# A change to a kernel

A Trainium2 kernel in raw Bass. Each change is traced through the code before it is run; then its result is given, and at the end why.

## The reference

~~~python
import numpy as np
import jax
import jax.numpy as jnp
def _softmax(x, axis=-1):
    return jax.nn.softmax(x, axis=axis)
def _gelu(x):
    return jax.nn.gelu(x, approximate=True)
def _silu(x):
    return jax.nn.silu(x)
def _sigmoid(x):
    return jax.nn.sigmoid(x)
def _layernorm(x, axis=-1, eps=1e-05):
    m = jnp.mean(x, axis=axis, keepdims=True)
    v = jnp.var(x, axis=axis, keepdims=True)
    return (x - m) / jnp.sqrt(v + eps)
def _scatter_add(tgt, idx, src, axis=0):
    return tgt.at[idx].add(src)
def _segment_sum(src, seg, n):
    return jax.ops.segment_sum(src, seg, n)
kernel_name = 'mk_adj_preln_d1_adj_r2_28c775'
def setup_inputs(seed: int=0):
    np.random.seed(seed)
    _w = jnp.asarray
    def _rec_inputs():
        import jax
        import jax.numpy as jnp
        _gk = jax.random.key(seed)
        x = -0.000929 + 1 * jax.random.normal(jax.random.fold_in(_gk, 1), (8192, 128), jnp.float32)
        _a = jax.random.bernoulli(jax.random.fold_in(_gk, 2), 0.000976562, (8192, 8192))
        _af = _a.astype(jnp.float32)
        adj = _af
        return (x, adj)
    x, adj = _rec_inputs()
    def _L0_gnn_setup():
        import jax, jax.numpy as jnp
        import numpy as np
        N, D = (4096, 128)
        EDGE_PROB = 0.005
        COS_EPS = 1e-08
        key = jax.random.key(seed)
        kx, ka = jax.random.split(key)
        x = jax.random.normal(kx, (N, D), dtype=jnp.float32)
        adj = (jax.random.uniform(ka, (N, N)) < EDGE_PROB).astype(jnp.float32)
        return {'t': jnp.float32(0.0), 'x': x, 'adj': adj, 'alpha': jnp.float32(0.5), 'beta': jnp.float32(1.0)}
    _L0_gnn_all = _L0_gnn_setup()
    _L0_gnn_in = {k: v for k, v in _L0_gnn_all.items() if k in ('t', 'alpha', 'beta')}
    del _L0_gnn_all
    return {'x': x, 'adj': adj, 'L0_gnn_t': _L0_gnn_in['t'], 'L0_gnn_alpha': _L0_gnn_in['alpha'], 'L0_gnn_beta': _L0_gnn_in['beta']}
def reference(x, adj, L0_gnn_t, L0_gnn_alpha, L0_gnn_beta):
    import jax
    import jax.numpy as jnp
    def _L0_gnn_ref(t, x, adj, alpha, beta):
        import jax, jax.numpy as jnp
        import numpy as np
        N, D = (4096, 128)
        EDGE_PROB = 0.005
        COS_EPS = 1e-08
        deg = jnp.clip(adj.sum(axis=1), 1.0)
        dis = deg ** (-0.5)
        adj_norm = dis[:, None] * adj * dis[None, :]
        diffusion = adj_norm @ x - x
        norms = jnp.maximum(jnp.linalg.norm(x, axis=-1), COS_EPS)
        sim = x @ x.T / (norms[:, None] * norms[None, :])
        attn = jax.nn.softmax(beta * sim * adj, axis=1)
        attn = jax.lax.stop_gradient(attn)
        return diffusion + jax.nn.sigmoid(alpha) * (attn @ x - x)
    h = jnp.maximum(_layernorm(x, axis=-1), 0.0)
    x = x + _L0_gnn_ref(L0_gnn_t, h, adj, L0_gnn_alpha, L0_gnn_beta)
    return x
_drawn_inputs = setup_inputs
def setup_inputs(seed=0):
    import zlib
    import numpy as np
    out = dict(_drawn_inputs(seed))
    spreads = {}
    factors = {}
    for name, (base, spread) in spreads.items():
        noise = np.random.default_rng([zlib.crc32(name.encode()), seed]).standard_normal(out[name].shape)
        drawn = base * np.exp(spread * noise) if base else spread * noise
        out[name] = jnp.asarray(drawn.astype(out[name].dtype))
    for name, factor in factors.items():
        out[name] = (out[name] * factor).astype(out[name].dtype)
    return out
~~~

## The kernel

This version passes the check below. Parts that the changes do not touch are left out, as marked.

~~~python
import numpy as np
import concourse.bass as bass
from concourse import mybir
P = 128
LN_EPS = 1e-5
COS_EPS = 1e-8
LN_SCALE = 14 * 0.6931471805599453
def gnn_block_kernel(nc, x, adj, alpha, beta, out):
    fp32 = mybir.dt.float32
    fp16 = mybir.dt.float16
    bf16 = mybir.dt.bfloat16
    fp8 = mybir.dt.float8e4
# ... lines 13 to 15 left out
    AX = mybir.AxisListType
    N = x.shape[0]
    TILES = N // P
    CH, Q, W, C, B = 4, 4, 4, 32, 4
    PT = 8
    PW = PT * P
    HALF = 512
    PANELS = TILES // PT
    UNITS = PANELS * TILES
    CHUNKS = PANELS * CH
    BLOCKS = CHUNKS * W
    GW = 16 * P
    HS = P + 2
# ... lines 29 to 45 stand in the diff
    x_again_v = x.rearrange("(p t r) d -> p r t d", t=PT, r=P)
    out_v = out.rearrange("(p t r) d -> p r t d", t=PT, r=P)
    adj_v = adj.rearrange("(p a c) j -> p c a j", a=32, c=C)
    at_dram = nc.dram_tensor("at_scratch", [CHUNKS, P, 4096], u32).ap()
    h_dram = nc.dram_tensor("h_scratch", [N, P], fp32).ap()
    h_v = h_dram.rearrange("(ch q w c b) d -> ch q c w (b d)", ch=CH, q=Q, w=W, c=C, b=B)
# ... lines 52 to 54 left out
    with ctx:
        def sb(name, shape, dt):
            return ctx.enter_context(nc.sbuf_tensor(name, shape, dt))
        def ps(name, shape, dt):
            return ctx.enter_context(nc.psum_tensor(name, shape, dt))
        def sem(name):
            return ctx.enter_context(nc.semaphore(name))
        arena = sb("arena", [P, 4 * 4096], fp32)
        uT_hi = sb("uT_hi", [P, N], fp16)
# ... lines 64 to 69 left out
        ptmp = sb("ptmp", [P, GW], fp32)
        ident32 = sb("ident32", [P, P], fp32)
        ones32 = sb("ones32", [1, P], fp32)
        same_c = sb("same_c", [P, P], fp32)
        ab_row = sb("ab_row", [1, 2], fp32)
        ab = sb("ab", [P, 2], fp32)
        ebias = sb("ebias", [P, 2], fp32)
        gate = sb("gate", [P, 1], fp32)
        gate_tmp = sb("gate_tmp", [P, 2], fp32)
        neg_1_gate = sb("neg_1_gate", [P, 1], fp32)
        degs = sb("degs", [P, 2 * TILES], fp32)
        dis2 = sb("dis2", [P, 2 * TILES], fp32)
        small = sb("small", [P, 2 * TILES], fp32)
        gz = sb("gz", [P, TILES], fp32)
        mv = sb("mv", [P, TILES, 2], fp32)
# ... lines 85 to 91 stand in the diff
        ssq = sb("ssq", [P, TILES], fp32)
        rnorm = sb("rnorm", [P, TILES], fp32)
        cos_ps = ps("cos_ps", [P, 2, PW], fp32)
        top_ps = ps("top_ps", [P, 4, HALF], fp32)
        ab_ps = top_ps[:, 3, 0:2]
        pairs_ps = top_ps[:, 3, 0:256]
        upper_ps = top_ps[:, 3, 256:512]
# ... lines 99 to 104 stand in the diff
                 for s in range(RS)]
        rows_words = [arena[:, 4096 * (3 - s):4096 * (4 - s)].bitcast(u32).rearrange("p (a l) -> p a l", l=P)
                      for s in range(RS)]
        rows_pairs = [arena[:, 4096 * (3 - s):4096 * (4 - s)].bitcast(mybir.dt.uint16).rearrange("p (r l) -> p r l", l=P)
                      for s in range(RS)]
# ... lines 110 to 120 stand in the diff
        ehi = ustage[:, 0:2048].bitcast(fp16).rearrange("p (s i) -> p s i", s=ES)
        elo = ustage[:, 2048:4096].bitcast(fp16).rearrange("p (s i) -> p s i", s=ES)
        y = [uT_hi[:, :].rearrange("p (s k) -> p s k", k=2 * P), uT_lo[:, :].rearrange("p (s k) -> p s k", k=2 * P)]
        y32 = ptmp[:, :].rearrange("p (g i) -> p g i", g=4)
# ... lines 125 to 127 left out
        slot8 = [s.bitcast(fp8).rearrange("p (w i b) -> p w i b", w=W, b=B) for s in slots]
        slotw = [s.bitcast(u32) for s in slots]
        SL = len(slots)
        hp = ustage[:, 0:2 * PW].rearrange("p (k t d) -> p k t d", k=2, d=P)
        o2 = ptmp[:, :].rearrange("p (k t d) -> p k t d", k=2, d=P)
# ... lines 133 to 140 left out
        x_loaded = [sem(f"x_loaded{g}") for g in range(CH)]
        vec_chain = sem("vec_chain")
        var_ready = sem("var_ready")
        std_ready = sem("std_ready")
        ln_ready = sem("ln_ready")
        relu_done = sem("relu_done")
        hvar_ready = sem("hvar_ready")
        norm_root = sem("norm_root")
        rnorm_ready = sem("rnorm_ready")
        acc_added = sem("acc_added")
        place_ready = sem("place_ready")
        deg_moved = sem("deg_moved")
        deg_in_place = sem("deg_in_place")
# ... lines 154 to 159 stand in the diff
        h_kept = [sem(f"h_kept{g}") for g in range(CH)]
        rows_loaded = [sem(f"rows_loaded{s}") for s in range(RS)]
        rows_summed = sem("rows_summed")
        upper_ready = sem("upper_ready")
# ... lines 164 to 174 left out
        acc_copied = sem("acc_copied")
# ... lines 176 to 189 left out
        def _(sp):
# ... lines 191 to 195 left out
            def keep_h(g):
                sp.wait_ge(relu_done, 16 * (g + 1))
                for q in range(Q):
                    sp.dma_start(h_v[g, q], x_st[C * q:C * (q + 1), 16 * g:16 * (g + 1), :].rearrange("c (w b) d -> c w (b d)", b=B)
                                 ).then_inc(h_kept[g], 16)
# ... lines 201 to 204 left out
            for g in range(2, CH):
                for q in range(Q):
                    load_x(g, q)
            keep_h(0)
            keep_h(1)
            def h_stored(half):
                sp.wait_ge(h_kept[2 * half], 16 * Q)
                sp.wait_ge(h_kept[2 * half + 1], 16 * Q)
            for m in range(BLOCKS):
# ... lines 214 to 221 stand in the diff
                    h_stored(half)
                    for g in range(2):
                        for q in range(Q):
                            sp.dma_start(h_again[half][C * q:C * (q + 1), 16 * g:16 * (g + 1), :].rearrange("c (w b) d -> c w (b d)", b=B),
                                         h_v[2 * half + g, q]).then_inc(h_back[half], 16)
            sp.wait_ge(rows_summed, 8 * CHUNKS)
            for w in range(W):
                sp.wait_ge(at_stored[w], 16 * CHUNKS)
            for k in range(CHUNKS):
                if k == 1:
                    sp.wait_ge(x_done, UNITS)
                elif k == 2:
                    sp.wait_ge(elo_done, UNITS)
                elif k >= 3 and k < SL:
                    sp.wait_ge(y_scaled, 8 * (k - 2))
                if k >= SL:
                    before = k - SL
                    if before % CH == CH - 1:
                        sp.wait_ge(tiles_done, PT // 2 * (before // CH + 1))
                    else:
                        sp.wait_ge(at_used, (CH - 1) * (before // CH) + before % CH + 1)
                sp.dma_start(slotw[k % SL], at_dram[ORDER.index((k // CH, k % CH))]).then_inc(at_loaded[k % SL], 16)
        @block.gpsimd
        def _(pool):
# ... lines 246 to 252 left out
            def load_rows(k, part):
                panel, ch = ORDER[k]
                q, half = part // 2, part % 2
                of = slice(16 * half, 16 * (half + 1))
                pool.dma_start(rows8[k % RS][C * q:C * (q + 1), of, :],
                               adj_v[panel][:, of, 2048 * ch + 512 * q:2048 * ch + 512 * (q + 1)]).then_inc(rows_loaded[k % RS], 16)
            pool.wait_ge(x_loaded[0], 16 * Q)
            for k in range(RS):
                for part in range(8):
                    load_rows(k, part)
            def tail_of_h(four):
                tiles = slice(4 * four, 4 * (four + 1))
                pool.wait_ge(hhi_ready, four // 2 + 1)
                nc.gpsimd.tensor_tensor(hlo[:, tiles, :], x_st[:, tiles, :], h1[:, tiles, 0:P], ALU.subtract).then_inc(hlo_ready, 1)
            for four in range(4):
                tail_of_h(four)
            def rest(n):
                pool.wait_ge(ef_done, n + 1)
                if n >= ES:
# ... lines 272 to 279 stand in the diff
                    tail_of_h(tails[n])
                for k in range(RS, CHUNKS):
                    part = n - first_unit(k)
                    if 0 <= part < 8:
                        if part == 0:
                            pool.wait_ge(rows_summed, 8 * (k - RS + 1))
                            pool.wait_ge(at_ready, W * (k - RS + 1))
                        load_rows(k, part)
        @block.scalar
        def _(act):
            for g in range(2):
                for q in range(2, Q):
                    act.dma_start(x_st[C * q:C * (q + 1), 16 * g:16 * (g + 1), :].rearrange("c (w b) d -> c w (b d)", b=B),
                                  x_v[g, q]).then_inc(x_loaded[g], 16)
            act.wait_ge(ab_copied, 1)
            nc.scalar.activation(gate_tmp[:, 0:1], ab[:, 0:1], ACT.Exp, scale=-1.0).then_inc(alpha_exp, 1)
# ... lines 296 to 307 stand in the diff
            def ssq_root(g):
                of = slice(16 * g, 16 * (g + 1))
                act.wait_ge(hvar_ready, g + 1)
                rough_root(vb[:, of], ssq[:, of]).then_inc(norm_root, 1)
            def head_of_h(hb):
                act.wait_ge(relu_done, 8 * (hb + 1))
                nc.scalar.activation(h1[:, 8 * hb:8 * (hb + 1), 0:P], x_st[:, 8 * hb:8 * (hb + 1), :], ACT.Copy).then_inc(hhi_ready, 1)
            def second_unit_rows():
                act.wait_ge(rnorm_ready, 1)
                for s in range(8, 16):
                    last = nc.scalar.activation(unit[1][:, s - 8, :], x_st[:, s, :], ACT.Copy, scale=rnorm[:, s:s + 1])
                last.then_inc(u1_ready, 1)
            var_root(0)
            relu(0, 0, 16)
            var_root(1)
            ssq_root(0)
            second_unit_rows()
            head_of_h(0)
            head_of_h(1)
            relu(1, 0, 16)
# ... lines 328 to 335 stand in the diff
                    act.wait_ge(u_ready, 2 * groups - 1)
                t0 = panel * PT
                for k, n in ((0, 3), (1, 3), (2, 2)):
# ... lines 339 to 349 stand in the diff
                nc.scalar.activation(ehi[:, n % ES, :], xm[:, n % XS, :], ACT.Exp, bias=ebias[:, 0:1],
                                     scale=ab[:, 1:2]).then_inc(ehi_done, 1)
                if n >= XS:
# ... lines 353 to 368 stand in the diff
            def load_base(panel):
                act.dma_start(hp[:, panel % 2, :, :], h_again_v[panel]).then_inc(base_loaded[panel % 2], 16)
                act.dma_start(o2[:, panel % 2, :, :], x_again_v[panel]).then_inc(base_loaded[panel % 2], 16)
            act.wait_ge(dis_ready, 1)
            for g in range(FOURS):
# ... lines 374 to 377 left out
                for t in range(4):
                    s = g * 4 + t
                    last = nc.scalar.activation(y32[:, g % 4, t * P:(t + 1) * P], h_again[s // 32][:, s % 32, :], ACT.Copy,
# ... lines 381 to 386 left out
            for panel in range(PANELS):
                for half in range(2):
                    act.wait_ge(out_ready, 2 * panel + half + 1)
                    of = slice(4 * half, 4 * (half + 1))
                    act.dma_start(out_v[panel][:, of, :], o2[:, panel % 2, of, :]).then_inc(out_stored[panel % 2], 16)
                if panel + 2 < PANELS:
                    act.wait_ge(out_stored[panel % 2], 16 * 2 * (panel // 2 + 1))
                    load_base(panel + 2)
            for s in range(2):
                act.wait_ge(out_stored[s], 16 * 2 * (PANELS // 2))
        @block.vector
        def _(dve):
            chain = [0]
            def link(ins):
                chain[0] += 1
                ins.then_inc(vec_chain, 1)
                dve.wait_ge(vec_chain, chain[0])
            def refine_root(value, root, tmp, to):
                for step in range(3):
                    link(nc.vector.scalar_tensor_tensor(out=tmp, in0=value, scalar=-0.5, in1=root, op0=ALU.mult, op1=ALU.mult))
                    link(nc.vector.tensor_tensor(tmp, tmp, root, ALU.mult))
                    last = nc.vector.scalar_tensor_tensor(out=root if step < 2 else to, in0=tmp, scalar=1.5, in1=root,
# ... lines 409 to 416 left out
            nc.vector.tensor_copy(same_c[:, 3 * C:4 * C], same_c[:, 0:C]).then_inc(same_ready, 1)
# ... lines 418 to 420 left out
            nc.vector.tensor_scalar(ebias[:, 0:1], ebias[:, 1:2], LN_SCALE, None, ALU.add).then_inc(ab_copied, 1)
# ... lines 422 to 424 left out
            nc.vector.tensor_scalar(neg_1_gate[:, :], gate[:, :], -1.0, -1.0, ALU.mult, ALU.add).then_inc(scalars_ready, 1)
            def stats_of_x(g, first, last):
                dve.wait_ge(x_loaded[g], 16 * Q)
                for s in range(first, last):
                    ins = nc.vector.bn_stats(out=stats[:, s, :], in_=x_st[:, 16 * g + s, :])
                link(ins)
            def mean_var(g):
                for s in range(16):
                    ins = nc.vector.bn_aggr(out=mv[:, 16 * g + s, :], in_=stats[:, s, :])
                return ins
            def early_var(g):
                of = slice(16 * g, 16 * (g + 1))
                link(mean_var(g))
                nc.vector.tensor_scalar(va[:, of], mv[:, of, 1], LN_EPS, None, ALU.add).then_inc(var_ready, 1)
            def early_shift(g):
                of = slice(16 * g, 16 * (g + 1))
                dve.wait_ge(std_ready, g + 1)
                link(refine_root(va[:, of], vb[:, of], vc[:, of], rstd[:, of]))
                nc.vector.scalar_tensor_tensor(out=shift[:, of], in0=mv[:, of, 0], scalar=-1.0, in1=rstd[:, of],
                                               op0=ALU.mult, op1=ALU.mult).then_inc(ln_ready, 1)
            def stats_of_h(g, first, last):
                dve.wait_ge(relu_done, 16 * g + last)
# ... lines 447 to 462 stand in the diff
                refine_root(ssq[:, of], vb[:, of], vc[:, of], rnorm[:, of]).then_inc(rnorm_ready, 1)
            def late_step(value, root, tmp, to, step):
                near = late_ps[:, 0:value.shape[-1]]
                if step == 0:
                    link(nc.vector.tensor_copy(near, root))
                link(nc.vector.scalar_tensor_tensor(out=tmp, in0=value, scalar=-0.5, in1=near, op0=ALU.mult, op1=ALU.mult))
# ... lines 469 to 493 stand in the diff
                    dve.wait_ge(norm_root, g + 1)
                late_step(ssq[:, of], vb[:, of], vc[:, of], rnorm[:, of], step)
            def first_unit_rows():
                dve.wait_ge(rnorm_ready, 1)
                nc.vector.tensor_tensor(unit[0], x_st[:, 0:8, :], rnorm[:, 0:8].unsqueeze(2).to_broadcast([P, 8, P]),
                                        ALU.mult).then_inc(u_ready, 1)
            def late_unit_rows(hb):
# ... lines 501 to 514 stand in the diff
            early_shift(0)
            stats_of_x(1, 0, 16)
# ... lines 517 to 523 stand in the diff
            copy_uT(0, 0)
            copy_uT(1, 1)
            def turn(m):
                k, w = m // W, m % W
                if w == 0:
                    dve.wait_ge(rows_loaded[k % RS], 16 * 8 * (k // RS + 1))
                if m >= W:
                    dve.wait_ge(x_done, B * (m - W + 1))
                    dve.wait_ge(at_stored[w], 16 * k)
                nc.vector.transpose(at_words[:, w, :].rearrange("p (a r) -> p a r", r=32),
                                    rows_words[k % RS][:, :, 32 * w:32 * (w + 1)]).then_inc(at_ready, 1)
            def sum_rows(k, part):
                if part == 0:
                    dve.wait_ge(rows_loaded[k % RS], 16 * 8 * (k // RS + 1))
                of = slice(64 * (k % 4) + 8 * part, 64 * (k % 4) + 8 * (part + 1))
                nc.vector.tensor_reduce(out=pairs_ps[:, of], in_=rows_pairs[k % RS][:, 8 * part:8 * (part + 1), :],
                                        axis=AX.X, op=ALU.add).then_inc(rows_summed, 1)
            def sum_bytes(batch):
                dve.wait_ge(rows_summed, 8 * 4 * (batch + 1))
                link(nc.vector.tensor_scalar(upper_ps, pairs_ps, 1.0 / PAIR, MAGIC - 1.0 / 1024, ALU.mult, ALU.add))
                link(nc.vector.tensor_scalar(upper, upper_ps, MAGIC, 255.0 * EIGHT, ALU.subtract, ALU.mult))
# ... lines 545 to 553 stand in the diff
                    last = nc.vector.tensor_reduce(out=rowsums[:, col:col + 32], in_=part, axis=AX.XY, op=ALU.add)
                last.then_inc(rowsums_ready, 1)
            def make_place():
                spread = ident32[:, :].rearrange("k (c b) -> k b c", b=B)
                for q in range(Q):
                    nc.vector.tensor_copy(place[:, :, q, :], spread).then_inc(place_ready, 1)
            def add_acc(run):
                panel, _, behind = RUNS[run]
                dve.wait_ge(attn_done, 16 * behind)
                dve.wait_ge(acc_copied, panel + 1)
                t0 = panel * PT
                for k, n in ((0, 3), (1, 3), (2, 2)):
                    of = slice(t0 + 3 * k, t0 + 3 * k + n)
                    last = nc.vector.tensor_tensor(asb[:, of, 0:P + 1], top_ps[:, k, 0:n * HS].rearrange("p (t d) -> p t d", d=HS)[:, :, 0:P + 1],
                                                   asb[:, of, 0:P + 1], ALU.add)
                last.then_inc(acc_added, 1)
            def clip_deg():
                dve.wait_ge(deg_done, 1)
                for k in range(4):
                    on = slice(C * k, C * (k + 1))
                    nc.vector.tensor_scalar(degs[on, TILES:2 * TILES], deg_ps[on, :, k],
                                            1.0 / EIGHT, 1.0, ALU.mult, ALU.max).then_inc(deg_ready, 1)
            def move_deg():
                dve.wait_ge(deg_moved, 1)
                for q in range(Q):
                    on = slice(C * q, C * (q + 1))
                    nc.vector.tensor_copy(degs[on, 0:TILES].rearrange("p (ch w b) -> p b ch w", ch=CH, w=W), deg_at[on, q]).then_inc(deg_in_place, 1)
            def masked(n):
                m = n // B
                dve.wait_ge(at_ready, m + 1)
                dve.wait_ge(cos_done, n + 1)
                if n >= XS:
# ... lines 586 to 634 stand in the diff
                    clip_deg()
                if n == UNITS - 3:
                    move_deg()
            dve.wait_ge(deg_root, 1)
            refine_root(degs[:, :], dis2[:, :], small[:, :], dis2[:, :]).then_inc(dis_ready, 1)
            for g in range(FOURS):
# ... lines 641 to 643 left out
                link(nc.vector.tensor_copy(yg[:, :, 0:P], y32g))
                nc.vector.tensor_tensor(yg[:, :, P:2 * P], y32g, yg[:, :, 0:P], ALU.subtract).then_inc(y_ready, 1)
            dve.wait_ge(acc_copied, PANELS)
            link(nc.vector.reciprocal(vc[:, :], asb[:, :, P]))
            link(nc.vector.tensor_scalar(gz[:, :], vc[:, :], gate[:, 0:1], None, ALU.mult))
            for panel in range(PANELS):
                o = o2[:, panel % 2, :, :]
                dve.wait_ge(base_loaded[panel % 2], 16 * 2 * (panel // 2 + 1))
                link(nc.vector.scalar_tensor_tensor(out=o, in0=hp[:, panel % 2, :, :], scalar=neg_1_gate[:, 0:1], in1=o,
                                                    op0=ALU.mult, op1=ALU.add))
                for t in range(PT):
                    u = panel * PT + t
                    last = nc.vector.scalar_tensor_tensor(out=o[:, t, :], in0=asb[:, u, 0:P], scalar=gz[:, u:u + 1],
                                                          in1=o[:, t, :], op0=ALU.mult, op1=ALU.add)
                link(last)
                for bank in range(PT // 2):
                    two = (2 * bank, 2 * bank + 1)
                    dve.wait_ge(tiles_done, PT // 2 * panel + bank + 1)
                    for part in range(2):
                        for t in two:
                            last = nc.vector.scalar_tensor_tensor(out=o[:, t, :], in0=acc2[panel % 2][:, t, part * P:(part + 1) * P],
# ... lines 665 to 672 left out
        def _(pe):
# ... lines 674 to 677 left out
            def transposed(hb, slot):
                if hb == 1:
                    pe.wait_ge(u1_ready, 1)
                else:
                    pe.wait_ge(u_ready, max(hb, 1))
# ... lines 683 to 685 left out
                last.then_inc(uT_done, 1)
            def own(uT, s):
                return uT[:, :].rearrange("d (x y b) -> d x b y", y=P, b=B)[:, s // B, s % B]
            def columns(uT, panel, half):
                ch, q = panel // 2, 2 * (panel % 2) + half
                return uT[:, :].rearrange("d (ch w q z) -> d ch q w z", ch=CH, w=W, q=Q)[:, ch, q]
            def cosines(n):
                panel, ch = ORDER[n // 16]
                s = 16 * ch + n % 16
                if n in AHEAD:
                    pe.wait_ge(x_done, n)
                elif n - 1 in AHEAD:
# ... lines 698 to 704 stand in the diff
                        last = nc.tensor.matmul(cos_ps[:, slot_of(n), q * HALF:(q + 1) * HALF].rearrange("p (w z) -> p w z", w=W),
                                                own(mine, s), columns(src, panel, q),
                                                start=(m == 0), stop=(m == 2), skip_group_check=True)
                last.then_inc(cos_done, 1)
            def degrees():
# ... lines 710 to 716 stand in the diff
                pe.wait_ge(deg_ready, 4)
                for b in range(B):
                    last = nc.tensor.matmul(top_ps[:, 3, 256 + TILES * b:256 + TILES * (b + 1)],
                                            place[:, b].rearrange("k q c -> k (q c)"), degs[:, TILES:2 * TILES],
                                            start=(b == 0), stop=True, skip_group_check=True)
                last.then_inc(deg_moved, 1)
            def sums(n):
                run = RUN_OF[n // 16]
# ... lines 725 to 742 stand in the diff
                    head = ehi[:, n % ES, t * P:(t + 1) * P]
                    tail = elo[:, n % ES, t * P:(t + 1) * P]
                    nc.tensor.matmul(top_ps[:, bank, col:col + P + 1], head, h1[:, s, 0:P + 1],
                                     start=(first and t % 3 == 0), stop=final, skip_group_check=True)
                    nc.tensor.matmul(top_ps[:, bank, col:col + P], head, hlo[:, s, :],
                                     start=False, stop=final, skip_group_check=True)
                    last = nc.tensor.matmul(top_ps[:, bank, col:col + P + 1], tail, h1[:, s, 0:P + 1],
                                            start=False, stop=final, skip_group_check=True)
                last.then_inc(attn_done, 1)
            pe.wait_ge(relu_done, 16)
            for k in range(WARM):
# ... lines 754 to 764 left out
            for k in range(CHUNKS):
                panel, ch = k // CH, k % CH
                if k == 0:
                    pe.wait_ge(x_done, UNITS)
                if panel == 1 and ch == 0:
                    pe.wait_ge(acc_copied, PANELS)
                if panel >= 2 and ch == 0:
                    pe.wait_ge(out_ready, 2 * (panel - 1))
# ... lines 773 to 778 left out
                if ch < CH - 1:
                    for j in range(16):
                        if panel == 0 and j % 4 == 0:
                            pe.wait_ge(y_ready, 4 * ch + j // 4 + 1)
# ... lines 783 to 809 left out
~~~

## The check

Each version is built for the chip and then run in the instruction-level simulator with its race detector on. The run must end, and the outputs must be finite and agree with the reference within bounds. A version can fail by a data race, a semaphore race, a deadlock, NaN or inf, wrong values, a read of memory that it has not written, or a refusal by the build. The simulator fills memory that was never written with NaN and refuses most reads of bytes that still belong to an earlier tile. The race detector takes semaphore waits and drains, with what follows from them, as order. Queue order serves between TensorE's matmuls and transposes, except in the row-tile case below; on another engine it does not order a compute instruction's write after an earlier compute instruction's read, whatever the distance. It also counts as data races, when nothing orders them, two engines on one PSUM bank and 32-partition quadrant, reads included; two matmuls from different row tiles of one tiling mode into one bank and quadrant; and two Pool instructions in which different Q7 cores both read or both write the same 16 partitions, the cores being counted from each operand's start partition. A wait on an engine's compute instruction covers its earlier compute instructions. Most reads of SBUF or PSUM bytes last written under another tensor's name are refused, padding included.

## Change 1, to the kernel above

~~~diff
--- before.py
+++ after.py
@@ -29,17 +29,20 @@
     XS, ES = 2, 4
     HB = TILES // 8
     READY = 2
-    WARM = 40
+    WARM = 24
     LAG = 3
     RS = 3
     EIGHT = 56
     PAIR = 256 * EIGHT
     FOURS = TILES // 4
     MAGIC = 1.5 * 2.0 ** 23
-    AHEAD = {18: 2, 22: 3, 56: 4, 60: 5, 73: 6, 77: 7}
-    ORDER = [(0, 0), (1, 0), (1, 1), (0, 1), (0, 2), (0, 3), (1, 2), (1, 3)] + [(p, ch) for p in range(2, PANELS) for ch in range(CH)]
-    RUNS = [(0, 0, 1), (1, 1, 3), (0, 3, 6), (1, 6, 8)] + [(p, CH * p, CH * (p + 1)) for p in range(2, PANELS)]
+    AHEAD = {22: 2, 30: 3, 66: 4, 78: 5, 98: 6, 106: 7}
+    ORDER = [(0, 0), (1, 0), (1, 1), (2, 1), (2, 0), (0, 1), (0, 2), (0, 3), (1, 2), (1, 3), (2, 2), (2, 3)]
+    ORDER += [(p, ch) for p in range(3, PANELS) for ch in range(CH)]
+    RUNS = [(0, 0, 1), (1, 1, 3), (2, 3, 5), (0, 5, 8), (1, 8, 10), (2, 10, 12)] + [(p, CH * p, CH * (p + 1)) for p in range(3, PANELS)]
+    ADDED = (3, 4, 5)
     RUN_OF = {k: r for r, (p, k0, k1) in enumerate(RUNS) for k in range(k0, k1)}
+    SUM_UNITS = [n for n in range(8, UNITS) if n % B in (0, 3) and n != 72 or n % B == 2 and 142 <= n < 182][:8 * CHUNKS]
     def slot_of(n):
         return (n + sum(1 for m in AHEAD if m <= n)) % 2
     x_v = x.rearrange("(ch q w c b) d -> ch q c w (b d)", ch=CH, q=Q, w=W, c=C, b=B)
@@ -85,7 +88,6 @@
         va = sb("va", [P, TILES], fp32)
         vb = sb("vb", [P, TILES], fp32)
         vc = sb("vc", [P, TILES], fp32)
-        hv = sb("hv", [P, TILES, 2], fp32)
         bits_bias = sb("bits_bias", [P, 1], fp32)
         rstd = sb("rstd", [P, TILES], fp32)
         shift = sb("shift", [P, TILES], fp32)
@@ -99,6 +101,7 @@
         deg_ps = top_ps[:, 3, 0:256].rearrange("p (t k) -> p t k", k=4)
         deg_at = top_ps[:, 3, 256:512].rearrange("p (b ch q w) -> p q b ch w", b=B, ch=CH, q=Q)
         late_ps = top_ps[:, 3, 256:512]
+        hstats = late_ps[:, 64:160].rearrange("p (s k) -> p s k", k=6)
         at_words = arena[:, 0:4096].bitcast(u32).rearrange("p (w i) -> p w i", w=W)
         at8 = arena[:, 0:4096].bitcast(fp8).rearrange("p (w i b) -> p w i b", w=W, b=B)
         rows8 = [arena[:, 4096 * (3 - s):4096 * (4 - s)].bitcast(fp8).rearrange("p (a l) -> p a l", l=HALF)
@@ -110,11 +113,11 @@
         x_st = asb[:, :, :].rearrange("p s d -> p (s d)")[:, P:P + N].rearrange("p (s d) -> p s d", d=P)
         unit = [xe[:, PW * hb:PW * (hb + 1)] for hb in range(READY)] + [ptmp[:, PW:2 * PW]] * (HB - READY)
         unit = [u.rearrange("p (s d) -> p s d", d=P) for u in unit]
-        rowsums = ptmp[:, 0:320]
-        upper = ptmp[:, 320:576]
-        bytesums = ptmp[:, 576:832]
-        stats = ptmp[:, 832:928].rearrange("p (s k) -> p s k", k=6)
-        hstats = ptmp[:, 928:1024].rearrange("p (s k) -> p s k", k=6)
+        rowsums = ptmp[:, 0:384]
+        upper = ptmp[:, 384:640]
+        bytesums = ptmp[:, 640:896]
+        stats = ptmp[:, 896:992].rearrange("p (s k) -> p s k", k=6)
+        hmeans = ptmp[:, 992:1024].rearrange("p (s k) -> p s k", k=2)
         place = ptmp[:, 1024:1536].rearrange("k (b q c) -> k b q c", b=B, q=Q)
         xm = xe[:, 0:2 * PW].rearrange("p (s i) -> p s i", s=XS)
         ef = xe[:, 2 * PW:4 * PW].rearrange("p (s i) -> p s i", s=XS)
@@ -154,6 +157,7 @@
         u_ready = sem("u_ready")
         u1_ready = sem("u1_ready")
         uT_done = sem("uT_done")
+        uT_hi_copied = sem("uT_hi_copied")
         uT_copied = sem("uT_copied")
         hhi_ready = sem("hhi_ready")
         hlo_ready = sem("hlo_ready")
@@ -214,8 +218,8 @@
                 w = m % W
                 sp.wait_ge(at_ready, m + 1)
                 sp.dma_start(at_dram[m // W, :, 1024 * w:1024 * (w + 1)], at_words[:, w, :]).then_inc(at_stored[w], 16)
-                if m in (13, 16):
-                    keep_h(2 if m == 13 else 3)
+                if m in (14, 21):
+                    keep_h(2 if m == 14 else 3)
                 if m // W in (CHUNKS - 3, CHUNKS - 2) and w == W - 1:
                     half = m // W - (CHUNKS - 3)
                     sp.wait_ge(rows_summed, 8 * (m // W + 1))
@@ -272,8 +276,8 @@
                     pool.wait_ge(attn_done, n - ES + 1)
                 nc.gpsimd.tensor_tensor(elo[:, n % ES, :], ef[:, n % XS, :], ehi[:, n % ES, :], ALU.subtract).then_inc(elo_done, 1)
             def first_unit(k):
-                return 16 * (k - RS) + (18 if k < 13 else 13)
-            tails = {7: 4, 9: 5, 11: 6, 13: 7, 48: 8, 50: 9, 52: 10, 54: 11, 64: 12, 66: 13, 68: 14, 70: 15}
+                return max(16 * (k - RS) + 13, SUM_UNITS[8 * (k - RS) + 7] + 1)
+            tails = {7: 4, 9: 5, 11: 6, 13: 7, 44: 8, 47: 9, 54: 10, 57: 11, 70: 12, 73: 13, 80: 14, 83: 15}
             for n in range(UNITS):
                 rest(n)
                 if n in tails:
@@ -296,12 +300,12 @@
             def rough_root(root, value):
                 half = 0.5 * 0.6931471805599453
                 return nc.scalar.activation(root, value.bitcast(mybir.dt.int32), ACT.Exp, scale=-half / 2 ** 23, bias=bits_bias[:, 0:1])
-            def var_root(g, groups=1):
-                of = slice(16 * g, 16 * (g + groups))
+            def var_root(g):
+                of = slice(16 * g, 16 * (g + 1))
                 act.wait_ge(var_ready, g + 1)
                 rough_root(vb[:, of], va[:, of]).then_inc(std_ready, 1)
             def relu(g, first, last):
-                act.wait_ge(ln_ready, min(g, 2) + 1)
+                act.wait_ge(ln_ready, g + 1)
                 for s in range(16 * g + first, 16 * g + last):
                     nc.scalar.activation(x_st[:, s, :], x_st[:, s, :], ACT.Relu, scale=rstd[:, s:s + 1],
                                          bias=shift[:, s:s + 1]).then_inc(relu_done, 1)
@@ -328,8 +332,8 @@
             def copy_acc(run):
                 panel, _, behind = RUNS[run]
                 act.wait_ge(attn_done, 16 * behind)
-                if run in (0, 4):
-                    groups = 1 if run == 0 else CH
+                if run in (0, 2, 6):
+                    groups = {0: 1, 2: 2, 6: CH}[run]
                     for g in range(groups):
                         act.wait_ge(h_kept[g], 16 * Q)
                     act.wait_ge(hlo_ready, 4 * groups)
@@ -339,11 +343,16 @@
                     last = nc.scalar.activation(asb[:, t0 + 3 * k:t0 + 3 * k + n, 0:P + 1],
                                                 top_ps[:, k, 0:n * HS].rearrange("p (t d) -> p t d", d=HS)[:, :, 0:P + 1], ACT.Copy)
                 last.then_inc(acc_copied, 1)
+            def copy_head(hb, slot):
+                act.wait_ge(uT_done, hb + 1)
+                nc.scalar.activation(uT_hi[:, PW * hb:PW * (hb + 1)], cos_ps[:, slot, :], ACT.Copy).then_inc(uT_hi_copied, 1)
             act.wait_ge(scalars_ready, 1)
             for n in range(UNITS):
                 run = RUN_OF[(n - LAG) // 16] if n >= LAG else 0
-                if n >= 16 and n - LAG + 1 == 16 * RUNS[run][2] and run not in (2, 3):
+                if n >= 16 and n - LAG + 1 == 16 * RUNS[run][2] and run not in ADDED:
                     copy_acc(run)
+                if n in AHEAD:
+                    copy_head(AHEAD[n], (slot_of(n) + 1) % 2)
                 act.wait_ge(x_done, n + 1)
                 if n >= ES:
                     act.wait_ge(attn_done, n - ES + 1)
@@ -353,16 +362,16 @@
                     act.wait_ge(elo_done, n - XS + 1)
                 nc.scalar.activation(ef[:, n % XS, :], xm[:, n % XS, :], ACT.Exp, bias=ebias[:, 0:1],
                                      scale=ab[:, 1:2]).then_inc(ef_done, 1)
-                if n in (3, 5, 45, 47, 61, 63):
-                    head_of_h({3: 2, 5: 3, 45: 4, 47: 5, 61: 6, 63: 7}[n])
-                elif n in (11, 49, 66):
-                    ssq_root({11: 1, 49: 2, 66: 3}[n])
-                elif n == 24:
-                    var_root(2, 2)
-                if 29 <= n < 45:
-                    relu(2, n - 29, n - 28)
-                elif 45 <= n < 61:
-                    relu(3, n - 45, n - 44)
+                if n in (3, 5, 38, 51, 64, 76):
+                    head_of_h({3: 2, 5: 3, 38: 4, 51: 5, 64: 6, 76: 7}[n])
+                elif n in (7, 55, 87):
+                    ssq_root({7: 1, 55: 2, 87: 3}[n])
+                elif n in (17, 39):
+                    var_root({17: 2, 39: 3}[n])
+                if 25 <= n < 49 and n % 3 != 0:
+                    relu(2, (n - 25) // 3 * 2 + (n - 25) % 3, (n - 25) // 3 * 2 + (n - 25) % 3 + 1)
+                elif 52 <= n < 76 and n % 3 != 0:
+                    relu(3, (n - 52) // 3 * 2 + (n - 52) % 3, (n - 52) // 3 * 2 + (n - 52) % 3 + 1)
                 if n == UNITS - 2:
                     act.wait_ge(deg_in_place, Q)
                     rough_root(dis2[:, :], degs[:, :]).then_inc(deg_root, 1)
@@ -447,16 +456,16 @@
                 for s in range(first, last):
                     ins = nc.vector.bn_stats(out=hstats[:, s, :], in_=x_st[:, 16 * g + s, :])
                 link(ins)
-            def mean_var_of_h(g):
-                for s in range(16):
-                    ins = nc.vector.bn_aggr(out=hv[:, 16 * g + s, :], in_=hstats[:, s, :])
-                return ins
-            def early_square_sums(g):
-                of = slice(16 * g, 16 * (g + 1))
-                link(mean_var_of_h(g))
-                link(nc.vector.tensor_tensor(ssq[:, of], hv[:, of, 0], hv[:, of, 0], ALU.mult))
-                link(nc.vector.tensor_tensor(ssq[:, of], ssq[:, of], hv[:, of, 1], ALU.add))
-                nc.vector.tensor_scalar(ssq[:, of], ssq[:, of], float(P), COS_EPS * COS_EPS, ALU.mult, ALU.max).then_inc(hvar_ready, 1)
+            def square_sums(g):
+                of = slice(16 * g, 16 * (g + 1))
+                halves = hstats.rearrange("p s (k m) -> p s k m", m=3)
+                link(nc.vector.tensor_copy(hmeans, halves[:, :, :, 1]))
+                link(nc.vector.tensor_tensor(hmeans, halves[:, :, :, 1], hmeans, ALU.mult))
+                link(nc.vector.scalar_tensor_tensor(out=hmeans, in0=hmeans, scalar=P / 2.0, in1=halves[:, :, :, 2],
+                                                    op0=ALU.mult, op1=ALU.add))
+                link(nc.vector.tensor_reduce(out=late_ps[:, 0:16], in_=hmeans, axis=AX.X, op=ALU.add))
+                nc.vector.tensor_scalar(ssq[:, of], late_ps[:, 0:16], COS_EPS * COS_EPS, None, ALU.max).then_inc(hvar_ready, 1)
+                dve.wait_ge(hvar_ready, g + 1)
             def early_norms(g):
                 of = slice(16 * g, 16 * (g + 1))
                 dve.wait_ge(norm_root, g + 1)
@@ -469,25 +478,23 @@
                 link(nc.vector.tensor_tensor(tmp, tmp, near, ALU.mult))
                 link(nc.vector.scalar_tensor_tensor(out=near if step < 2 else to, in0=tmp, scalar=1.5, in1=near,
                                                     op0=ALU.add, op1=ALU.mult))
-            def late_scale(step):
-                of = slice(32, TILES)
+            def late_var(g):
+                of = slice(16 * g, 16 * (g + 1))
+                link(mean_var(g))
+                link(nc.vector.tensor_copy(late_ps[:, 0:16], mv[:, of, 1]))
+                nc.vector.tensor_scalar(va[:, of], late_ps[:, 0:16], LN_EPS, None, ALU.add).then_inc(var_ready, 1)
+                dve.wait_ge(var_ready, g + 1)
+            def late_scale(g, step):
+                of = slice(16 * g, 16 * (g + 1))
                 if step == 0:
-                    dve.wait_ge(std_ready, 3)
-                if step < 3:
-                    late_step(va[:, of], vb[:, of], vc[:, of], rstd[:, of], step)
-                else:
-                    link(nc.vector.tensor_copy(late_ps[:, 0:32], rstd[:, of]))
-                    nc.vector.scalar_tensor_tensor(out=shift[:, of], in0=mv[:, of, 0], scalar=-1.0, in1=late_ps[:, 0:32],
-                                                   op0=ALU.mult, op1=ALU.mult).then_inc(ln_ready, 1)
-                    dve.wait_ge(ln_ready, 3)
-            def late_square_sums(g):
-                of = slice(16 * g, 16 * (g + 1))
-                both = late_ps[:, 32:64].rearrange("p (s k) -> p s k", k=2)
-                link(nc.vector.tensor_copy(both, hv[:, of, :]))
-                link(nc.vector.tensor_tensor(vc[:, of], hv[:, of, 0], both[:, :, 0], ALU.mult))
-                link(nc.vector.tensor_tensor(both[:, :, 0], vc[:, of], both[:, :, 1], ALU.add))
-                nc.vector.tensor_scalar(ssq[:, of], both[:, :, 0], float(P), COS_EPS * COS_EPS, ALU.mult, ALU.max).then_inc(hvar_ready, 1)
-                dve.wait_ge(hvar_ready, g + 1)
+                    dve.wait_ge(std_ready, g + 1)
+                late_step(va[:, of], vb[:, of], vc[:, of], rstd[:, of], step)
+            def late_shift(g):
+                of = slice(16 * g, 16 * (g + 1))
+                link(nc.vector.tensor_copy(late_ps[:, 0:16], rstd[:, of]))
+                nc.vector.scalar_tensor_tensor(out=shift[:, of], in0=mv[:, of, 0], scalar=-1.0, in1=late_ps[:, 0:16],
+                                               op0=ALU.mult, op1=ALU.mult).then_inc(ln_ready, 1)
+                dve.wait_ge(ln_ready, g + 1)
             def late_norms(g, step):
                 of = slice(16 * g, 16 * (g + 1))
                 if step == 0:
@@ -501,14 +508,17 @@
                 of = slice(8 * hb, 8 * (hb + 1))
                 if hb > READY:
                     dve.wait_ge(uT_done, hb)
-                link(nc.vector.tensor_copy(late_ps[:, 64:72], rnorm[:, of]))
-                nc.vector.tensor_tensor(unit[hb], x_st[:, of, :], late_ps[:, 64:72].unsqueeze(2).to_broadcast([P, 8, P]),
+                link(nc.vector.tensor_copy(late_ps[:, 16:24], rnorm[:, of]))
+                nc.vector.tensor_tensor(unit[hb], x_st[:, of, :], late_ps[:, 16:24].unsqueeze(2).to_broadcast([P, 8, P]),
                                         ALU.mult).then_inc(u_ready, 1)
                 dve.wait_ge(u_ready, hb)
             def copy_uT(hb, slot):
                 dve.wait_ge(uT_done, hb + 1)
                 of = slice(PW * hb, PW * (hb + 1))
-                link(nc.vector.tensor_copy(uT_hi[:, of], cos_ps[:, slot, :]))
+                if hb < READY:
+                    link(nc.vector.tensor_copy(uT_hi[:, of], cos_ps[:, slot, :]))
+                else:
+                    dve.wait_ge(uT_hi_copied, hb - READY + 1)
                 nc.vector.tensor_tensor(uT_lo[:, of], cos_ps[:, slot, :], uT_hi[:, of], ALU.subtract).then_inc(uT_copied, 1)
             stats_of_x(0, 0, 16)
             early_var(0)
@@ -517,7 +527,7 @@
             early_var(1)
             for four in range(4):
                 stats_of_h(0, 4 * four, 4 * (four + 1))
-            early_square_sums(0)
+            square_sums(0)
             early_norms(0)
             first_unit_rows()
             early_shift(1)
@@ -545,9 +555,11 @@
                 link(nc.vector.tensor_tensor(bytesums, pairs_ps, upper, ALU.subtract))
                 chunks = bytesums.rearrange("p (k a h) -> p a k h", k=4, h=2)
                 if batch == 0:
-                    parts = [(0, chunks[:, :, 0:4:3, :]), (32, chunks[:, :, 1:3, :])]
+                    parts = [(0, chunks[:, :, 0:1, :]), (32, chunks[:, :, 1:3, :]), (64, chunks[:, :, 3:4, :])]
                 elif batch == 1:
-                    parts = [(256, chunks[:, :, 0:2, :]), (288, chunks[:, :, 2:4, :])]
+                    parts = [(320, chunks[:, :, 0:1, :]), (256, chunks[:, :, 1:4, :])]
+                elif batch == 2:
+                    parts = [(288, chunks[:, :, 0:2, :]), (352, chunks[:, :, 2:4, :])]
                 else:
                     parts = [(32 * batch, chunks)]
                 for col, part in parts:
@@ -586,49 +598,48 @@
                     dve.wait_ge(ef_done, n - XS + 1)
                 nc.vector.tensor_tensor(xm[:, n % XS, :], cos_ps[:, slot_of(n), :], at8[:, m % W, :, n % B], ALU.mult).then_inc(x_done, 1)
             turn(0)
-            piece = 0
+            XSTATS = {6: (2, 0, 4), 7: (2, 4, 9), 8: (2, 9, 10), 9: (2, 10, 11), 11: (2, 11, 12), 12: (2, 12, 13), 13: (2, 13, 14),
+                      14: (2, 14, 16), 24: (3, 0, 1), 25: (3, 1, 2), 27: (3, 2, 3), 28: (3, 3, 4), 29: (3, 4, 5), 31: (3, 5, 6),
+                      32: (3, 6, 7), 33: (3, 7, 8), 34: (3, 8, 13), 35: (3, 13, 14), 36: (3, 14, 15), 37: (3, 15, 16)}
+            HSTATS = {0: (1, 0, 4), 2: (1, 4, 8), 3: (1, 8, 12), 4: (1, 12, 16),
+                      46: (2, 0, 5), 47: (2, 5, 6), 48: (2, 6, 7), 49: (2, 7, 8), 50: (2, 8, 13), 51: (2, 13, 14), 52: (2, 14, 15), 53: (2, 15, 16),
+                      75: (3, 0, 1), 76: (3, 1, 2), 77: (3, 2, 3), 79: (3, 3, 4), 80: (3, 4, 5), 81: (3, 5, 6), 82: (3, 6, 11),
+                      83: (3, 11, 12), 84: (3, 12, 13), 85: (3, 13, 15), 86: (3, 15, 16)}
             for n in range(UNITS):
                 if n in AHEAD:
                     copy_uT(AHEAD[n], (slot_of(n) + 1) % 2)
                 masked(n)
-                if n in (16 * RUNS[2][2] + LAG - 1, 16 * RUNS[3][2] + LAG - 1):
-                    add_acc(2 if n < 16 * RUNS[3][2] else 3)
+                for run in ADDED:
+                    if n == 16 * RUNS[run][2] + LAG - 1:
+                        add_acc(run)
                 if n % B == 1 and n // B + 1 < BLOCKS:
                     turn(n // B + 1)
-                elif (n % B in (0, 3) or n in (134, 138, 142, 146, 150)) and piece < 8 * CHUNKS:
+                elif n in SUM_UNITS:
+                    piece = SUM_UNITS.index(n)
                     sum_rows(piece // 8, piece % 8)
-                    piece += 1
-                if 1 <= n < 9:
-                    stats_of_h(1, 2 * n - 2, 2 * n)
-                elif 31 <= n < 47:
-                    stats_of_h(2, n - 31, n - 30)
-                elif 48 <= n < 64:
-                    stats_of_h(3, n - 48, n - 47)
-                if 6 <= n < 22:
-                    g, o = 2 + (n - 6) // 8, (n - 6) % 8
-                    stats_of_x(g, 2 * o, 2 * (o + 1))
-                    if o == 7:
-                        link(mean_var(g))
-                if n in (9, 47, 64):
-                    link(mean_var_of_h({9: 1, 47: 2, 64: 3}[n]))
-                elif n in (10, 48, 65):
-                    late_square_sums({10: 1, 48: 2, 65: 3}[n])
-                elif n in (12, 13, 14):
-                    late_norms(1, n - 12)
-                elif n in (50, 51, 52):
-                    late_norms(2, n - 50)
-                elif n in (67, 68, 69):
-                    late_norms(3, n - 67)
-                elif n == 23:
-                    nc.vector.tensor_scalar(va[:, 32:TILES], mv[:, 32:TILES, 1], LN_EPS, None, ALU.add).then_inc(var_ready, 1)
-                elif n in (25, 26, 27, 28):
-                    late_scale(n - 25)
-                elif n in (15, 19, 53, 57, 70, 74):
-                    late_unit_rows({15: 2, 19: 3, 53: 4, 57: 5, 70: 6, 74: 7}[n])
-                elif n == 100:
+                if n in XSTATS:
+                    stats_of_x(*XSTATS[n])
+                if n in HSTATS:
+                    stats_of_h(*HSTATS[n])
+                if n in (15, 38):
+                    late_var(2 if n == 15 else 3)
+                elif n in (19, 20, 21, 41, 42, 43):
+                    late_scale(2 if n < 30 else 3, (n - 19) % 22)
+                elif n in (23, 45):
+                    late_shift(2 if n == 23 else 3)
+                elif n in (6, 54, 86):
+                    square_sums({6: 1, 54: 2, 86: 3}[n])
+                elif n in (10, 58, 90):
+                    for step in range(2):
+                        late_norms({10: 1, 58: 2, 90: 3}[n], step)
+                elif n in (14, 61, 93):
+                    late_norms({14: 1, 61: 2, 93: 3}[n], 2)
+                elif n in (18, 26, 62, 70, 94, 102):
+                    late_unit_rows({18: 2, 26: 3, 62: 4, 70: 5, 94: 6, 102: 7}[n])
+                elif n == 130:
                     make_place()
-                if n in (TILES - 1, 2 * TILES - 1):
-                    sum_bytes(n // TILES)
+                if n in (74, 138):
+                    sum_bytes(n // TILES - 1)
                 elif n % TILES == TILES - 10 and n > 2 * TILES:
                     sum_bytes(n // TILES)
                 if n == UNITS - 6:
@@ -698,7 +709,7 @@
                     pe.wait_ge(uT_copied, AHEAD[n - 1] + 1)
                 elif n >= 2:
                     pe.wait_ge(x_done, n - 1)
-                if panel < 2 and n % 8 == 0:
+                if panel < 3 and n % 8 == 0:
                     pe.wait_ge(uT_copied, max(s // 8 + 1, 2))
                 for m, (mine, src) in enumerate(((uT_hi, uT_hi), (uT_hi, uT_lo), (uT_lo, uT_hi))):
                     for q in range(2):
@@ -710,7 +721,8 @@
                 pe.wait_ge(same_ready, 1)
                 pe.wait_ge(rowsums_ready, PANELS)
                 nc.tensor.matmul(top_ps[:, 3, 0:256], same_c[:, :], rowsums[:, 0:256], start=True, stop=False, skip_group_check=True)
-                nc.tensor.matmul(top_ps[:, 3, 0:TILES], same_c[:, :], rowsums[:, 256:320], start=False, stop=True,
+                nc.tensor.matmul(top_ps[:, 3, 0:96], same_c[:, :], rowsums[:, 256:352], start=False, stop=False, skip_group_check=True)
+                nc.tensor.matmul(top_ps[:, 3, 64:96], same_c[:, :], rowsums[:, 352:384], start=False, stop=True,
                                  skip_group_check=True).then_inc(deg_done, 1)
             def degrees_to_tiles():
                 pe.wait_ge(place_ready, Q)
@@ -725,18 +737,18 @@
                 panel, k0, k1 = RUNS[run]
                 s = 16 * ORDER[n // 16][1] + n % 16
                 first, final = n == 16 * k0, n == 16 * k1 - 1
-                if first and run in (1, 2):
+                if first and 0 < run <= ADDED[0]:
                     pe.wait_ge(acc_copied, run)
-                elif first and run in (3, 4):
-                    pe.wait_ge(acc_added, run - 2)
+                elif first and run and run - 1 in ADDED:
+                    pe.wait_ge(acc_added, run - len(ADDED))
                 elif first and run:
-                    pe.wait_ge(acc_copied, run - 2)
+                    pe.wait_ge(acc_copied, run - len(ADDED))
                 if n == UNITS - 9:
                     degrees()
                 if n == UNITS - 7:
                     degrees_to_tiles()
                 pe.wait_ge(elo_done, n + 1)
-                if panel < 2 and n % 4 == 0:
+                if panel < 3 and n % 4 == 0:
                     pe.wait_ge(hlo_ready, s // 4 + 1)
                 for t in range(PT):
                     bank, col = t // 3, t % 3 * HS
~~~

### Trace

1. Hunks in order.
   - Constants: WARM, AHEAD, ORDER, RUNS, ADDED, SUM_UNITS.
   - `hv` goes; `hstats` moves into `late_ps[:, 64:160]` (PSUM bank 3).
   - `ptmp` is re-cut: `rowsums` 0:384, `upper` 384:640, `bytesums` 640:896, `stats` 896:992, `hmeans` 992:1024.
   - New semaphore `uT_hi_copied`.
   - Sync: `keep_h(2)`, `keep_h(3)` at m = 14, 21.
   - Pool: `first_unit`, `tails`.
   - Scalar: `relu`, `var_root`, `copy_acc`, new `copy_head`, new unit numbers.
   - Vector: `square_sums`, `late_var`, `late_scale`, `late_shift`, `late_unit_rows`, `copy_uT`, parts of `sum_bytes`, new loop schedule.
   - Tensor: uT waits, `degrees`, waits of `sums`.

2. ORDER has 12 + 5·4 = 32 entries, equal to CHUNKS. RUNS (0,0,1), (1,1,3), (2,3,5), (0,5,8), (1,8,10), (2,10,12) match its panels. ACT copies runs 0, 1, 2, 6 to 10: eight, so `acc_copied` reaches PANELS. In `sums`, runs 1 to 3 wait `acc_copied` 1 to 3, runs 4 to 6 wait `acc_added` 1 to 3, and run 7 waits `acc_copied` 4, which is run 6's copy. The accumulator banks 0 to 2 are handed over each time.

3. SUM_UNITS: base units from 8 number 252, less 72, plus ten (142 to 178), so 261 cut to 256. None has n % 4 == 1, so the `elif` loses none. Index 31 is unit 71 and index 32 is 75; `sum_bytes(0)` is at 74. Index 63 is 136 and 64 is 139; batch 1 is at 138. Index 95 is 180 and 96 is 183; batch 2 is at 182. Index 127 is 244 and 128 is 247; batch 3 is at 246. Index 255 is 500; batch 7 is at 502. No `pairs_ps` column is overwritten early, and no batch waits for a sum later in its own queue.

4. Can Pool stall the rows? `first_unit(3)` = max(13, 24) = 24, loading through 31; turn(12), at n = 45, needs it. After the skip of 72, chunk k = 7 loads at 89 to 96; turn(28) is at 109. The last, k = 31, starts at max(461, 453) = 461 and ends at 468, before turn(124) at 493. `at_ready` for chunk k−3 is complete at 16(k−3)+9, earlier than the load. Sync at m = 119 waits `rows_summed` 240 (unit 468), and turn(124) needs store 120 only at 493. No cycle.

5. `keep_h(2)` at m = 14 blocks Sync until relu_done 48. ACT's group 2 relus run n = 25 to 47 where n % 3 != 0, indices 0 to 15 once each. The first turn to need a later store is turn(19), n = 73, so it clears. Group 3 runs 52 to 74; `keep_h(3)` follows turn(21), n = 81.

6. Statistics hand-offs. `late_var(2)` DVE 15, `var_root(2)` ACT 17, scale 19 to 21, shift 23, relu 25. Group 3: 38, 39, 41 to 43, 45, 52. (n−19) % 22 gives 0, 1, 2 at 41 to 43. Square sums 6/54/86, roots 7/55/87, norms 10/58/90 and 14/61/93, unit rows 18, 26, 62, 70, 94, 102. Each waiter follows its producer in unit order; XSTATS and HSTATS cover 0 to 16 for each group.

7. Does bank 3 scratch get clobbered? `late_ps` shares columns with `upper_ps`. `sum_bytes(0)` at 74 falls between group 2's use of hstats (46 to 54) and group 3's (75 to 86). `near`, columns 0:16, lives over 10–14, 19–21, 41–43, 58–61, 90–93; nothing else writes these columns inside those spans, and unit rows use 16:24. The writes are 4-byte fp32. The Trainium skill limits VectorE to one PSUM tensor input: `square_sums` first copies the means to `hmeans`, so each later instruction reads at most one. Each step is linked or waited on.

8. `square_sums` arithmetic: per half, 64·mean² plus the third field, taken as the count-scaled variance that `bn_aggr` would combine. Summing the two halves of 64 gives the sum of squares, which `P / 2.0` matches. The Trainium skill does not say the layout of that record; the intended formula is consistent.

9. Could the moved hstats meet the tensor engine in bank 3 during the prelude? `stats_of_h(0)` now writes it while WARM matmuls may run after `relu_done` 16. Their target is on left-out lines, so nothing is concluded. Printed tensor work in bank 3 is `ab_ps`, consumed before by the scalar set-up, and `degrees`, which waits `rowsums_ready` 8.

10. `copy_head`: ACT waits `uT_done` hb+1 and reads `cos_ps[:, slot]`. DVE waits `uT_hi_copied` hb−1 before reading the same banks, so the PSUM collision the Trainium skill warns of is excluded. DVE's other reads then concern the other slot, two different banks. cosines(n+1) waits `uT_copied`, which follows both readers. At n = 22, `slot_of(22)` equals `slot_of(21)`, so the transposes take the other slot and cosines(22) waits x_done 22. ACT reaches `copy_head` before waiting x_done 23, so the exchange is not circular.

11. Are panel 2's columns present? Panel 2 uses uT group 1, so half-blocks 2 and 3. It starts at n = 48; cosines(31) already waited `uT_copied` 4. Group 2 rows start at 96 (blocks 4, 5 at 66, 78) and group 3 at 112 (98, 106). `hlo_ready` 12 comes at Pool 57 and 16 at 83, ahead of use; heads at 38, 51, 64, 76 follow their relus.

12. Panel 2's early copy writes asb over x_st. With 130 floats per tile, panel 2 spans 2080:3120, so x_st tiles 15 to 23: groups 0 and 1. Run 2 at n = 82 waits `h_kept` 0, 1 and `hlo_ready` 8, the latter also following the heads. Unit rows 2 and 3 at 18 and 26 reach ACT through x_done. Panel 1 ends at 2080, before tile 16 (2176), and is covered by run 0's waits. Run 6 waits all four groups.

13. Degrees: batch 0 puts panels 0, 1, 2 at 0, 32, 64; batch 1 puts panel 2 at 320 and panel 0 at 256; batch 2 puts panel 1 at 288 and panel 2 at 352. The matmuls add 256:352 to 0:96 and 352:384 to 64:96, which sums every chunk once. `place` is written at 130, after `uT_done` 8 was waited at 106.

14. No printed line yields a fault. The riskiest access is ACT's new read of `cos_ps`, closed by `dve.wait_ge(uT_hi_copied, hb - READY + 1)` and the later `uT_copied` wait. The residue is the unseen WARM target. The forecast is a pass.

Verdict before the run: it passes the check (chance of passing: 83 in 100).

### Result

The version passed the check. It also gave the right result on a Trainium2 chip.

## Why change 1 passed

A near version deadlocked:

~~~text
DeadlockException: Deadlock detected!
simulate(): machine quiescent with 44 timeline(s) still parked — deadlock:
  core 0 I-102: parked on SemWait { wait: SyncWait { sync_type: semaphore, id: 141, ant_name: Some("at_ready"), wait_mode: sem_ge_imm, wait_value: Some(13), wait_reg: None }, receive_overhead_ns: 0 }
  core 0 I-10475: parked on SemWait { wait: SyncWait { sync_type: semaphore, id: 147, ant_name: Some("x_done"), wait_mode: sem_ge_imm, wait_value: Some(43), wait_reg: None }, receive_overhead_ns: 29 }
~~~

From that version to this one:

~~~diff
--- before.py
+++ after.py
@@ -363,6 +363,6 @@
                 nc.scalar.activation(ef[:, n % XS, :], xm[:, n % XS, :], ACT.Exp, bias=ebias[:, 0:1],
                                      scale=ab[:, 1:2]).then_inc(ef_done, 1)
-                if n in (3, 5, 39, 51, 64, 76):
-                    head_of_h({3: 2, 5: 3, 39: 4, 51: 5, 64: 6, 76: 7}[n])
+                if n in (3, 5, 38, 51, 64, 76):
+                    head_of_h({3: 2, 5: 3, 38: 4, 51: 5, 64: 6, 76: 7}[n])
                 elif n in (7, 55, 87):
                     ssq_root({7: 1, 55: 2, 87: 3}[n])
~~~

The place most easily broken is the scalar engine's `if`/`elif` chain. It carries heads, square roots and `var_root`, and only the first matching branch runs. In this version `n in (3, 5, 38, 51, 64, 76)` shares no unit with `(7, 55, 87)` or `(17, 39)`, so `var_root(3)` runs at 39 and its `std_ready` increment makes 4. At unit 41 the vector engine calls `late_scale(3, 0)`, whose `dve.wait_ge(std_ready, g + 1)` is then met.

In the near version 39 stood in the head tuple. `head_of_h(4)` took the branch and `var_root(3)` was never issued. The fourth `std_ready` never comes, so the vector engine parks after `masked(41)` (`x_done` 42) and `turn(11)` (`at_ready` 12).

The message fits. `x_done` 43 is what scalar unit 42, or `cosines(44)`, waits for. `at_ready` 13 is likely Sync's wait at m = 12. The two printed lines do not show the `std_ready` wait itself; the code supplies it.

Moving the head to 38 is safe: it needs `relu_done` 40, and group 2's relus have given 41 by the end of unit 37. The rule, a wait needs its increment to be issued, comes from the code.

The trace in hindsight. No step led the forecast astray, but step 9's list of printed tensor work in bank 3 leaves out `degrees_to_tiles`, which is issued after `degrees`. Step 6 decided it: it set `late_var` 38, `var_root` 39 and scale "41 to 43" in order. It did not test whether 39 also matched an earlier branch of the chain, which is the near version's fault; step 11 lists the heads at 38, 51, 64, 76 without making the comparison. Step 9 left the WARM target open, step 8 rested on the `bn_stats` record layout, and step 12 on an `asb` width that is not printed. The checker pass settles the WARM doubt for the checker, and the correct values, also seen on the chip, support the record layout.

To carry over. When work is rescheduled by unit number inside one `if`/`elif` chain, check that the unit sets of the branches are disjoint, because a shadowed branch drops its semaphore increment and parks the engine that waits for it.
